# A change to a kernel

A Trainium2 kernel in raw Bass. Each change is traced through the code before it is run; then its result is given, and at the end why.

## The inputs

From the reference program:

~~~python
kernel_name = 'mk_macaron_d1_jaxref_r8_867f2d'
_drawn_inputs = setup_inputs
def setup_inputs(seed: int=0):
    np.random.seed(seed)
    _w = jnp.asarray
    def _L0_attn_setup():
        import jax, jax.numpy as jnp
        import numpy as np
        B, L, D = (2, 256, 128)
        H, HD = (16, 64)
        LD = 32
        key = jax.random.key(seed)
        ks = jax.random.split(key, 6)
        s = lambda fan_in: 1.0 / np.sqrt(fan_in)
        x_bld = jax.random.normal(ks[0], (B, L, D), dtype=jnp.float32)
        Wq = jax.random.normal(ks[1], (D, H, HD), dtype=jnp.float32) * s(D)
        Wkv_down = jax.random.normal(ks[2], (D, LD), dtype=jnp.float32) * s(D)
        Wk_up = jax.random.normal(ks[3], (LD, H, HD), dtype=jnp.float32) * s(LD)
        Wv_up = jax.random.normal(ks[4], (LD, H, HD), dtype=jnp.float32) * s(LD)
        Wout = jax.random.normal(ks[5], (H, HD, D), dtype=jnp.float32) * s(H * HD)
        return {'x_bld': x_bld, 'Wq': Wq, 'Wkv_down': Wkv_down, 'Wk_up': Wk_up, 'Wv_up': Wv_up, 'Wout': Wout}
    _L0_attn_in = _L0_attn_setup()
    def _L0_ffn_setup():
        import jax, jax.numpy as jnp
        import numpy as np
        INT4_QMAX = 7.0
        def simulate_quantize_int4(w):
            scale = jnp.max(jnp.abs(w)) / INT4_QMAX
            q = jnp.clip(jnp.round(w / scale), -8.0, 7.0)
            return q * scale
        key = jax.random.key(seed)
        k_x, k_w, k_bias, k_a, k_b = jax.random.split(key, 5)
        d_in, features, rank = (128, 128, 16)
        x = jax.random.normal(k_x, (4, 1024, d_in), dtype=jnp.float32)
        kernel = jax.random.normal(k_w, (d_in, features), dtype=jnp.float32)
        bias = jax.random.normal(k_bias, (features,), dtype=jnp.float32)
        a = jax.random.normal(k_a, (d_in, rank), dtype=jnp.float32) * (1.0 / np.sqrt(d_in))
        b = jax.random.normal(k_b, (rank, features), dtype=jnp.float32) * 0.01
        return {'x': x, 'kernel': kernel, 'bias': bias, 'a': a, 'b': b}
    _L0_ffn_in = _L0_ffn_setup()
    _d = {'L0_attn_x_bld': _L0_attn_in['x_bld'], 'L0_attn_Wq': _L0_attn_in['Wq'], 'L0_attn_Wkv_down': _L0_attn_in['Wkv_down'], 'L0_attn_Wk_up': _L0_attn_in['Wk_up'], 'L0_attn_Wv_up': _L0_attn_in['Wv_up'], 'L0_attn_Wout': _L0_attn_in['Wout'], 'L0_ffn_kernel': _L0_ffn_in['kernel'], 'L0_ffn_bias': _L0_ffn_in['bias'], 'L0_ffn_a': _L0_ffn_in['a'], 'L0_ffn_b': _L0_ffn_in['b']}
    _x0 = _d['L0_attn_x_bld']
    _d['L0_attn_x_bld'] = jax.random.normal(jax.random.fold_in(jax.random.key(seed), 1), (16, 512, 128), dtype=_x0.dtype)
    del _x0
    return _d
def setup_inputs(seed=0):
    import zlib
    import numpy as np
    out = dict(_drawn_inputs(seed))
    spreads = {}
    factors = {'L0_ffn_a': 8.0, 'L0_ffn_b': 8.0}
    for name, (base, spread) in spreads.items():
        noise = np.random.default_rng([zlib.crc32(name.encode()), seed]).standard_normal(out[name].shape)
        drawn = base * np.exp(spread * noise) if base else spread * noise
        out[name] = jnp.asarray(drawn.astype(out[name].dtype))
    for name, factor in factors.items():
        out[name] = (out[name] * factor).astype(out[name].dtype)
    return out
~~~

## The kernel

This version passes the check below. Parts that the changes do not touch are left out, as marked.

~~~python
from contextlib import ExitStack
import concourse.bass as bass
from concourse import mybir
F32 = mybir.dt.float32
F32R = mybir.dt.float32r
ALU = mybir.AluOpType
ACT = mybir.ActivationFunctionType
AX = mybir.AxisListType
P = 128
B, L, D = 16, 512, 128
H, HD, LD = 16, 64, 32
RANK = 16
TT = L // P
HG = P // LD
G = H // HG
# ... lines 16 to 18 left out
KS = 3 * LD
TRIO = 3
HALF_TILE = P // 2
# ... lines 22 to 33 left out
LATER = [slice(REGION * (TT - 1) + 2 * j + 2, REGION * (TT - 1) + 2 * j + 4) for j in range(TT - 1)]
PLACES = [(0, REGION, 0, 2, 2, TT), (2, REGION + 2, 0, 2, 1, TT), (REGION + 2, REGION, 0, 0, 2, TT - 1),
# ... lines 36 to 43 stand in the diff
HALF_UNITS = ([unit for p in (0, 2) for unit in (
    [(p, 7)], [(p, 6), (p, 0)], [(p, 5), (p, 1)], [(p, 4), (p, 2)],
# ... lines 46 to 54 left out
def turn_of(b, half):
    return order_of(b).index((half, None))
# ... lines 57 to 63 stand in the diff
PARTS_OF = [[None, (0, 1), (1, 1), (2, 1), (3, 1)], [None, (0, 2), (2, 2)], [None, (0, 4)], [None]]
BANKS = [(g, j, part) for g in range(G) for j, parts in enumerate(PARTS_OF) for part in parts]
SCORES = len(BANKS)
GROUP_SCORES = SCORES // G
DMA = 16
Q_DMAS = 3 * HG // 2
def wait_batch(eng, sem, t, off, per, k):
    if t * per + off * per + k > 0:
        eng.wait_ge(sem, t * per + off * per + k)
def nth(par):
    return DMA // 2, DMA - DMA // 2 * par
# ... lines 75 to 77 left out
    8, 8, 8, 10, 11, 11, 13, 14, 15, 15, 17, 18, 19, 20, 21, 23, 23, 24, 28, 28, 29, 31, 32, 33, 34, 35, 36, 37, 37,
    38, 39, 39, 40, 42, 44, 45, 45, 50]
# ... lines 80 to 86 stand in the diff
ONES_AT = [21, 34, 50, 50]
LAST_WEIGH_AT = [[10, 13, 13, 14], [21, 21, 25, 31], [33, 40, 40, 40], [42, 50, 51, 52]]
# ... lines 89 to 95 stand in the diff
SUM_AT = 4
STATS_AT = 6
LOW_AT = [14, 17, 21, 31, 34, 39]
TAIL_SUM_AT = 27
# ... lines 100 to 105 stand in the diff
ADD_AT = [[7, 9, 19], [27, 30, 30], [41, 41, 44], [45, 46, 48]]
FIRST_RSTD_AT = 28
RSTD_AT = 4
# ... lines 109 to 120 stand in the diff
OPENING_BIAS_AT = 4
LAST_ADD_AT = [[10, 22, 22], [22, 24, 25], [28, 29, 34], [40, 40, 42]]
# ... lines 123 to 138 left out
def macaron_block(nc, x, wq, wkv_down, wk_up, wv_up, wout, ffn_w, ffn_bias, ffn_a, ffn_b, out):
    ctx = ExitStack()
    with ctx:
        def sb(name, shape, dt=F32):
            return ctx.enter_context(nc.sbuf_tensor(name, shape, dt))
        def sem(name):
            return ctx.enter_context(nc.semaphore(name))
        x_tiles = x.rearrange("b (i p) d -> b p i d", p=P)
        out_tiles = out.rearrange("b (i p) d -> b p i d", p=P)
        y_sb = sb("y_sb", [P, G, L])
        y_norm = sb("y_norm", [P, G, L])
        wq_in = y_norm[:, 0:2].rearrange("p g l -> p (g l)")
# ... lines 151 to 157 stand in the diff
        centering = sb("centering", [P, P])
        ones = sb("ones", [P, P])
        neg_half = sb("neg_half", [P, TT])
        row_ones = sb("row_ones", [P, G * TT + LD])
# ... lines 162 to 170 stand in the diff
        x_in = sb("x_in", [P, 2, TT, D])
        x1 = sb("x1", [P, 2, TT, D])
        x1_back = sb("x1_back", [P, TT, D])
        x2 = sb("x2", [P, TT, D])
        x2b = sb("x2b", [P, TT, D])
        f_stats = sb("f_stats", [P, 2, TT, 6])
        f_mv = sb("f_mv", [P, 2, TT, 2])
        f_var = sb("f_var", [P, 2, TT])
        f_rstd = sb("f_rstd", [P, 2, TT])
        f_shift = sb("f_shift", [P, 2, TT])
        t_stats = sb("t_stats", [P, TT, 6])
        t_mv = sb("t_mv", [P, TT, 2])
        t_var = sb("t_var", [P, TT])
        t_rstd = sb("t_rstd", [P, TT])
        xn = sb("xn", [P, TT, D])
        x_t = sb("x_t", [P, L])
        x_high = sb("x_high", [P, L], F32R)
        x_low = sb("x_low", [P, L], F32R)
# ... lines 189 to 199 stand in the diff
        first_probs = [sb(f"first_probs{i}", [P, HG, L]) for i in range(2)]
        later_probs = [[sb(f"later_probs{j}_{i}", [P, HG, L - P * j]) for j in range(1, TT)] for i in range(2)]
        totals = [sb(f"totals{i}", [P, HG, L - P]) for i in range(2)]
        ffn_in, b_in = totals[1][:, 0, 0:D], totals[1][0:RANK, 1, 0:D]
        early = later_probs[1][0][:].rearrange("p e q -> p (e q)")
        wq_t = early[:, 0:H // 2 * D].rearrange("p (j d) -> p j d", d=D)
        wk_t = early[:, H // 2 * D:H // 2 * (D + LD)].rearrange("p (j c) -> p j c", c=LD)
# ... lines 207 to 215 left out
        ring, (aux, score0, score1, y_bank, den_bank) = banks[:RING], banks[RING:]
# ... lines 217 to 227 left out
        bias_loaded = sem("bias_loaded")
        w_loaded = sem("w_loaded")
        wkv_loaded = sem("wkv_loaded")
        late_loaded = sem("late_loaded")
        const_made = sem("const_made")
# ... lines 233 to 238 left out
        xb_made = sem("xb_made")
        f_dve = sem("f_dve")
        f_moments = sem("f_moments")
        f_pool = sem("f_pool")
        f_rstd_made = sem("f_rstd_made")
        f_normed = sem("f_normed")
        f_full = sem("f_full")
        f_free = sem("f_free")
        xh_made = sem("xh_made")
        qh_made = sem("qh_made")
        kh_made = sem("kh_made")
        low_made = sem("low_made")
        x1_saved = [sem("x1_saved0"), sem("x1_saved1")]
# ... lines 252 to 258 stand in the diff
        mask_made = sem("mask_made")
        mask_kept = sem("mask_kept")
# ... lines 261 to 263 left out
        pv_done = sem("pv_done")
# ... lines 265 to 272 left out
        x2_closed = sem("x2_closed")
        t_dve = sem("t_dve")
        t_moments = sem("t_moments")
        t_pool = sem("t_pool")
        t_rstd_made = sem("t_rstd_made")
        x2b_made = sem("x2b_made")
        x2b_begun = sem("x2b_begun")
        half_out = sem("half_out")
        t_full = sem("t_full")
        t_free = sem("t_free")
        out_stored = sem("out_stored")
        waits_passed = sem("waits_passed")
        def wait_batch_alone(eng, sem, t, off, per, k):
            wait_batch(eng, sem, t, off, per, k)
            eng.sem_inc(waits_passed, 1)
# ... lines 288 to 293 left out
        def is_first(t):
            return t == -2
        def low_by_pool(t):
            return t == -1
        def front_bank(t, u):
            own = (score0, score1, y_bank, den_bank)
            return own[u - QUERY_UNIT] if is_first(t) and QUERY_UNIT <= u < QUERY_UNIT + G else aux
# ... lines 301 to 308 left out
        def stack_head(eng, par, half, e, parts=range(3)):
            for part in parts:
                src = (q_high, q_high, q_low)[part]
                dst = q_stack[par][part * LD:(part + 1) * LD, half * PAIRS + e].rearrange("c w o q -> c (w o q)")
                eng.dma_start(dst.bitcast(F32), src[e * LD:(e + 1) * LD, half].rearrange("c w o q -> c (w o q)").bitcast(F32)
                              ).then_inc(q_stacked[half][e // 2], DMA)
        def place_keys(eng, par):
            staged = keys_staged[:].rearrange("c (b k) -> c b k", k=HALF_TILE).bitcast(F32)
            for to, step, of, of_step, at_once, count in PLACES:
                eng.dma_start(every(keys[par][0:KS].bitcast(F32), to, step, at_once, count),
                              every(staged, of, of_step, at_once, count)).then_inc(keys_landed, DMA)
        block = ctx.enter_context(nc.Block())
        @block.sync
        def _(sp):
            sp.dma_start(ffn_in, ffn_w).then_inc(ffn_loaded, DMA)
# ... lines 324 to 331 stand in the diff
            ):
                sp.dma_start(dst, src).then_inc(late_loaded, DMA)
            def one_round(t, par):
                attend, top, prep, end = stages(t)
                def place_max(half):
                    wait_batch_alone(sp, a_free, t, 1 - half, A_UNITS, turn_of(t + 1 - half, half) + 1)
                    dst = q_stack[(1 + half + par) % 2][KC:KM, half * PAIRS:(half + 1) * PAIRS]
                    sp.dma_start(dst.rearrange("o p w e q -> o (p w) (e q)").bitcast(F32),
# ... lines 340 to 349 stand in the diff
                    sp.dma_start(x1_back[:], out_tiles[t - 1]).then_inc(x1_loaded, DMA)
                if t + 3 < B:
                    wait_batch_alone(sp, f_free, t, 1, F_UNITS, 2)
                    sp.dma_start(x_in[:, 1 - par], x_tiles[t + 3]).then_inc(x_loaded[1 - par], DMA)
                if prep:
                    wait_batch_alone(sp, f_free, t, 2, F_UNITS, 2)
                    sp.dma_start(out_tiles[t + 2], x1[:, par]).then_inc(x1_saved[par], DMA)
                def stack_queries(half):
                    wait_batch_alone(sp, f_free, t, 2, F_UNITS, QUERY_UNIT + 2 * (half + 1))
                    wait_batch_alone(sp, s_full, t, 0, SCORES, SCORES // 2 * (half + 1))
                    if low_by_pool(t):
                        sp.wait_ge(low_made, 2 + G // 2 * (half + 1))
# ... lines 362 to 366 left out
                if is_first(t):
                    sp.wait_ge(f_free, KEYS_UNIT + 1)
# ... lines 369 to 375 left out
                if end:
                    first = 0
                    if not attend:
                        first = TT // 2
# ... lines 380 to 396 left out
        def _(pool):
# ... lines 398 to 450 left out
            def one_round(t, par):
                attend, top, prep, end = stages(t)
# ... lines 453 to 482 left out
                def add_probs(off, g, j):
# ... lines 484 to 489 left out
                    nc.gpsimd.tensor_tensor(total, first_probs[g % 2][:, :, P:] if j == 1 else total, probs_of(g, j)[:],
                                            ALU.add).then_inc(added, 1)
                def scale_y(g):
# ... lines 493 to 495 left out
                    nc.gpsimd.tensor_tensor(y_norm[:, g, :], y_sb[:, g, :], y_norm[:, g, :], ALU.mult).then_inc(y_normed, 1)
                def take_low(n):
                    pool.wait_ge(f_free, F_UNITS + n + 3)
                    if n > 0:
                        pool.wait_ge(low_made, n)
                    if n == 0:
                        pool.wait_ge(xh_made, 2)
                        nc.gpsimd.tensor_tensor(x_low[:], x_copy, x_high[:].bitcast(F32), ALU.subtract).then_inc(low_made, 1)
                    elif n == 1:
                        pool.wait_ge(kh_made, 2)
                        low = keys_staged[LD:2 * LD, :]
                        nc.gpsimd.tensor_tensor(low, keys_copy, low.bitcast(F32), ALU.subtract).then_inc(low_made, 1)
                    else:
                        g = n - 2
# ... lines 510 to 515 stand in the diff
                            take_low(n)
                    if is_first(t) and u == 0:
# ... lines 518 to 526 left out
                    for off, there in ((-1, end), (0, attend)):
                        for g in range(G):
                            for j in range(1, TT):
                                if there and (t + off < B - 1 or g < POOL_GROUPS) and u - SCORES * off == add_at(t + off, g, j):
                                    add_probs(off, g, j)
                    if prep and u == rstd_at:
                        second_rstd()
# ... lines 534 to 563 stand in the diff
            for dst, src in ((a_in[:], ffn_a), (b_in, ffn_b)):
                act.dma_start(dst, src).then_inc(ffn_loaded, DMA)
# ... lines 566 to 568 left out
            ):
                act.dma_start(dst, src).then_inc(w_loaded, DMA)
            def mask_queries(i, g):
                heads = q_stack[i][KS:KC, 2 * g:2 * (g + 1)].rearrange("r p w e q -> r (p w e) q")
                nc.scalar.activation(heads, mask_q[:, None, :].broadcast_to([MASK_ROWS, HG * SUB, HALF_TILE]),
                                     ACT.Copy).then_inc(mask_kept, 1)
            def keep_transposed(half):
# ... lines 576 to 579 left out
                nc.scalar.activation(wk_t[:, js, :].rearrange("p j c -> p (j c)"), k_bank[:, 0:HG * LD],
                                     ACT.Copy).then_inc(w_act, 1)
# ... lines 582 to 584 left out
            def one_round(t, par):
                attend, top, prep, end = stages(t)
# ... lines 587 to 611 left out
                def front_copy(n):
# ... lines 613 to 619 left out
                    elif n == 2:
                        nc.scalar.activation(x_high[:], front_bank(t, n)[:], ACT.Copy).then_inc(xh_made, 1)
                        if low_by_pool(t):
                            nc.scalar.activation(x_copy, front_bank(t, n)[:], ACT.Copy).then_inc(f_free, 1)
                    elif QUERY_UNIT <= n < QUERY_UNIT + G:
                        g = n - QUERY_UNIT
                        for stacked in q_stacked[g // 2]:
                            wait_batch(act, stacked, t, 2, Q_DMAS * DMA, 0)
                        nc.scalar.activation(q_high[:, g // 2, :, g % 2, :],
                                             front_bank(t, n)[:].rearrange("p (w q) -> p w q", q=HALF_TILE),
                                             ACT.Copy).then_inc(qh_made, 1)
                        if low_by_pool(t):
                            nc.scalar.activation(y_sb[:, g], front_bank(t, n)[:], ACT.Copy).then_inc(f_free, 1)
                        if is_first(t) and g == G - 1:
                            act.wait_ge(qh_made, 2)
                            for e in range(PAIRS // 2):
                                stack_head(act, par, 0, e, range(2))
                    elif n == KEYS_UNIT:
                        wait_batch(act, keys_landed, t, 2, len(PLACES) * DMA, 0)
# ... lines 639 to 654 stand in the diff
                    if attend:
                        exp(u)
                    for i in range(TT):
                        if prep and u == norm_at[i]:
                            normalise(i)
                    if is_first(t) and u == norm_at[TT - 1]:
# ... lines 661 to 667 left out
        def _(pe):
# ... lines 669 to 671 left out
            pe.wait_ge(const_made, 2)
            warm(WARM[0])
            pe.wait_ge(ffn_loaded, 3 * DMA)
            pe.wait_ge(const_made, 5)
# ... lines 676 to 703 left out
            def transpose_values():
                pe.wait_ge(late_loaded, 2 * DMA)
                for j in range(H // 2):
                    last = nc.tensor.transpose(ring[2][:, j * LD:(j + 1) * LD], wv_in[:, j * P:(j + 1) * P],
                                               identity[0:LD, 0:LD])
                last.then_inc(w_pe, 1)
            def value_products():
                pe.wait_ge(w_dve, 8)
                for j in range(H // 2):
                    for odd, o_bank in enumerate(ring[0:2]):
                        rows = slice(odd * HD, (odd + 1) * HD)
                        e, g = (2 * j + odd) % HG, (2 * j + odd) // HG
                        last = nc.tensor.matmul(o_bank[e * LD:(e + 1) * LD, g * D:(g + 1) * D], wv_t[rows, j, :],
                                                wout_in[rows, j, :], start=True, stop=True)
                last.then_inc(w_pe, 1)
            def one_round(t, par):
                attend, top, prep, end = stages(t)
                front_at = OPENING_FRONT_AT if t < 0 else FRONT_AT
                def score(u):
                    g, j, part = BANKS[u]
                    n, bank = L - P * j, score_bank(t, u)
# ... lines 725 to 756 left out
                        last = row_sums(-1, g, i, of[:, :, (i - j) * P:(i - j + 1) * P], start=False, stop=(j == TT - 1))
                    return last
# ... lines 759 to 765 stand in the diff
                    if j == 0:
                        row_sums(off, g, 0, first_probs[g % 2][:, :, 0:P], start=(g == 0), stop=False)
                        wait_batch(pe, y_free, t, off, G, g)
                    if direct_sums(t + off, g):
                        last = last_sums(g, j)
# ... lines 771 to 777 stand in the diff
                    if t == B:
# ... lines 779 to 784 left out
                def max_unit(off, v):
                    half, unit = order_of(t + off)[v]
                    bank = max_bank(t + off, v)
                    wait_batch(pe, a_free, t, off, A_UNITS, v - RING + 1)
                    if unit is None:
                        wait_batch(pe, max_made, t, off, 2, half + 1)
                        nc.tensor.transpose(bank[0:MAX_ROWS, 0:P], maxima[:, half].rearrange("q p w -> q (p w)"),
                                            identity[:]).then_inc(a_full, 1)
                        return
                    if unit in (HALF_UNITS[0], HALF_UNITS[PAIR_UNITS]):
                        wait_batch(pe, q_stacked[half][HALF_UNITS.index(unit) // PAIR_UNITS], t, off, Q_DMAS * DMA, Q_DMAS * DMA)
                    if v == 0:
                        wait_batch(pe, keys_landed, t, off, len(PLACES) * DMA, len(PLACES) * DMA)
# ... lines 798 to 809 left out
                def front_unit(u):
                    bank = front_bank(t, u)
# ... lines 812 to 815 left out
                    if is_first(t) and u == KEYS_UNIT:
                        pe.wait_ge(w_dve, 5)
                    if is_first(t) and QUERY_UNIT <= u < QUERY_UNIT + G:
                        pe.wait_ge(w_dve, 6 + (u - QUERY_UNIT) // 2)
# ... lines 820 to 827 stand in the diff
                    if u in (0, 2):
                        if u == 0:
                            wait_batch(pe, x_loaded[par], t, 2, *nth(par))
                        for i in range(TT):
                            if u == 2:
                                wait_batch(pe, f_normed, t, 2, TT, i + 1)
                            of = xn[:, i, :] if u else x_in[:, par, i, :]
                            last = nc.tensor.transpose(bank[:, i * P:(i + 1) * P], of, identity[:])
                    elif u == 1:
# ... lines 837 to 845 stand in the diff
                                         for w in (query_high, query_low))
# ... lines 847 to 856 stand in the diff
                        nc.tensor.matmul(score0[:, 0:P], identity[:], identity[:], start=True, stop=True)
                def tail_waits(u):
                    wait_batch(pe, t_free, t, -1, T_UNITS, u)
                    if prep:
                        turns = sum(at < (PROJECT_AT[0], *TAIL_AT)[u] for at in front_at)
                        wait_batch(pe, f_free, t, 2, F_UNITS, turns)
                    elif u == 0:
                        pe.wait_ge(f_free, F_UNITS * B)
                def stay_busy(n):
                    pe.wait_ge(exp_done, B * SCORES)
                    for _ in range(n):
                        nc.tensor.matmul(score1[:, 0:L // 2], identity[:], w_out[:, 0:2, :], start=True, stop=True)
                def stay_busy_by_columns(n):
                    pe.wait_ge(exp_done, B * SCORES)
# ... lines 871 to 904 left out
                for u in range(SCORES):
# ... lines 906 to 918 left out
                    for off, there in ((-1, end), (0, attend)):
                        for g in range(G):
                            if there and not direct_sums(t + off, g) and u - SCORES * off == ones_at(t + off, g):
                                weigh_ones(off, g)
                    for i in range(TT):
                        if end and u == PROJECT_AT[i]:
                            project_out(i)
                    if end and u in TAIL_AT:
# ... lines 927 to 939 stand in the diff
                        query_products(0)
                    if is_first(t) and u == front_at[2]:
# ... lines 942 to 944 left out
        def _(dve):
            dve.wait_ge(ffn_loaded, 3 * DMA)
# ... lines 947 to 956 left out
            dve.wait_ge(x_loaded[0], DMA)
            for i in range(TT):
                last = nc.vector.bn_stats(f_stats[:, 0, i, :], x_in[:, 0, i, :])
            last.then_inc(f_dve, 1)
# ... lines 961 to 970 left out
            nc.vector.tensor_tensor(quant[:, 1], score0[:, 0:D], quant[:, 0], ALU.add).then_inc(w_dve, 1)
            dve.wait_ge(w_pe, 3)
            nc.vector.tensor_scalar(w_ffn[:], score1[:, 0:D], 0.5, None, ALU.mult).then_inc(w_dve, 1)
# ... lines 974 to 984 left out
            def keep_values():
                dve.wait_ge(w_pe, 8)
                nc.vector.tensor_copy(wv_t[:].rearrange("p j c -> p (j c)"), ring[2][:, 0:H // 2 * LD]).then_inc(w_dve, 1)
                dve.wait_ge(w_pe, 9)
                for odd, o_bank in enumerate(ring[0:2]):
                    for e in (odd, odd + 2):
                        rows = slice(e * LD, (e + 1) * LD)
# ... lines 992 to 1002 stand in the diff
                attend, top, prep, end = stages(t)
# ... lines 1004 to 1009 stand in the diff
                        last = nc.vector.bn_stats(stats[:, i, :], src[:, i, :])
                    last.then_inc(chain, 1)
                def moments(stats, mv, chain, per, k, off, done):
                    wait_batch_alone(dve, chain, t, off, per, k)
                    for i in range(TT):
                        last = nc.vector.bn_aggr(mv[:, i, :], stats[:, i, :])
                    last.then_inc(done, 1)
                def max_unit(off, v):
                    half, unit = order_of(t + off)[v]
                    bank = max_bank(t + off, v)
                    wait_batch(dve, a_full, t, off, A_UNITS, v + 1)
                    if unit is None:
                        wait_batch(dve, max_landed[half], t, off, DMA, 0)
                        nc.vector.tensor_scalar(max_t[half][:], bank[0:MAX_ROWS, 0:P], -1.0, None, ALU.mult).then_inc(a_free, 1)
# ... lines 1024 to 1061 left out
                def closing():
                    invert()
                    wait_batch_alone(dve, den_free, t, -1, 1, 1)
                    for i in range(TT):
# ... lines 1066 to 1069 left out
                        if i % 2:
                            wait_batch(dve, den_made, t, -1, G, i + 1)
                            wait_batch(dve, y_free, t, -1, G, G)
                            nc.vector.tensor_tensor(y_norm[:, :, tile], y_sb[:, :, tile], y_norm[:, :, tile],
                                                    ALU.mult).then_inc(y_closed, 1)
                    wait_batch(dve, x1_loaded, t, -1, DMA, DMA)
                    for i in range(TT - 1):
                        dve.wait_ge(out_full, i + 1)
                        nc.vector.tensor_tensor(x2[:, i, :], out_tile(t, i), x1_back[:, i, :],
                                                ALU.add).then_inc(x2_closed, 1)
                    for i in range(TT - 1):
                        dve.wait_ge(x2_closed, i + 1)
                        nc.vector.bn_stats(t_stats[:, i, :], x2[:, i, :])
                    wait_batch(dve, t_full, t, -1, T_UNITS, 1)
                    nc.vector.tensor_tensor(x2[:, TT - 1, :], out_tile(t, TT - 1), x1_back[:, TT - 1, :],
                                            ALU.add).then_inc(t_free, 1)
# ... lines 1086 to 1135 stand in the diff
                        for v in range(A_UNITS):
# ... lines 1137 to 1154 stand in the diff
                        spread(SPREAD_AT.index(u))
                    if end and not attend and u == INVERT_AT:
                        closing()
                    for off, there in ((-1, end), (0, attend)):
# ... lines 1159 to 1184 left out
~~~

## The check

Each version is built for the chip and then run in the instruction-level simulator with its race detector on. The run must end, and the outputs must be finite and agree with the reference within bounds. A version can fail by a data race, a semaphore race, a deadlock, NaN or inf, wrong values, a read of memory that it has not written, or a refusal by the build. The simulator fills memory that was never written with NaN and refuses most reads of bytes that still belong to an earlier tile.

## Change 1, to the kernel above

~~~diff
--- before.py
+++ after.py
@@ -36,8 +36,9 @@
           (2 * REGION + 4, REGION, 2, 0, 2, TT - 2), (3 * REGION + 6, REGION, 4, 0, 2, TT - 3)]
 MASK_CHAIN = TRIO + 2 + 2 + TRIO + 1 + 2 + 1
 MASK_STEPS = MASK_CHAIN + 2 * 4
-F_UNITS = 9
+F_UNITS = 8
 HALF = H // 2
+LATS = 3
 RING = 3
 PAIRS = HALF // 2
 MAX_ROWS = PAIRS * SUB
@@ -57,7 +58,6 @@
 def last_of(b, half):
     return max(v for v, (of, unit) in enumerate(order_of(b)) if of == half and unit)
 KEYS_UNIT, QUERY_UNIT = 3, 4
-LATENT_UNIT = QUERY_UNIT + G
 T_UNITS = 3
 EARLY_MASKS = 2
 STEPS = G * TT
@@ -80,7 +80,7 @@
 FIRST_MAX_AT = [
     4, 4, 4, 4, 6, 11, 11, 12, 12, 12, 12, 16, 16, 18, 18, 19, 19, 19, 23, 23, 25, 25, 28, 32, 34, 34, 36, 36, 39,
     40, 40, 41, 42, 44, 45, 46, 46, 50]
-FRONT_AT = [1, 4, 12, 16, 19, 30, 33, 37, 41]
+FRONT_AT = [1, 4, 12, 16, 19, 30, 33, 37]
 PROJECT_AT = [21, 22, 25, 27]
 TAIL_AT = [35, 43]
 WEIGH_AT = [[9, 9, 9, 13], [17, 21, 21, 21], [32, 34, 34, 34], [47, 50, 50, 50]]
@@ -89,7 +89,7 @@
 LAST_ONES_AT = [33, 40, 49, 54]
 assert all(a <= b for at in (MAX_AT, FIRST_MAX_AT) for a, b in zip(at, [*at[1:], MAX_AT[0] + SCORES]))
 MASK_AT = [23, 31, 36, 37]
-FRONT_ACT_AT = [3, 7, 13, 17, 20, 31, 34, 38, 42]
+FRONT_ACT_AT = [3, 7, 13, 17, 20, 31, 34, 38]
 NORM_AT = [9, 9, 9, 9]
 TAIL_ACT_AT = 36
 READ_AT = [16, 30, 37, 50]
@@ -100,6 +100,7 @@
 TAIL_STATS_AT = 28
 OUT_AT = 43
 NEXT_STATS_AT = 21
+TURN_AT = 17
 INVERT_AT = 6
 SPREAD_AT = [8, 9, 14, 18]
 SCALE_AT = [14, 15, 22, 22]
@@ -109,12 +110,14 @@
 TAIL_RSTD_AT = 34
 BIAS_AT = 1
 TAIL_BIAS_AT = 30
-OPENING_FRONT_AT = [0, 2, 6, 13, 18, 19, 27, 36, 41]
-OPENING_FRONT_ACT_AT = [0, 9, 22, 30, 32, 35, 37, 40, 41]
+OPENING_FRONT_AT = [0, 2, 6, 13, 18, 19, 27, 36]
+OPENING_FRONT_ACT_AT = [0, 9, 22, 30, 32, 35, 37, 40]
 OPENING_NORM_AT = [8, 12, 13, 14]
 OPENING_SUM_AT = 1
 OPENING_STATS_AT = 3
 OPENING_LOW_AT = [25, 26, 27, 30, 37, 38]
+OPENING_TURN_AT = 26
+VALUES_AT = 41
 OPENING_NEXT_STATS_AT = 24
 OPENING_FIRST_RSTD_AT = 40
 OPENING_RSTD_AT = 7
@@ -151,7 +154,7 @@
         wout_in = y_norm[:, 2:4].rearrange("p g (e o) -> p (g e) o", o=D)
         wk_in = y_sb[0:LD, 0:2].rearrange("p g l -> p (g l)")
         wv_in = y_sb[0:LD, 2:4].rearrange("p g l -> p (g l)")
-        wkv3 = sb("wkv3", [P, 3, LD])
+        wkv4 = sb("wkv4", [P, HG, LD])
         a_in = sb("a_in", [P, RANK])
         half_bias = sb("half_bias", [P, D])
         identity = sb("identity", [P, P])
@@ -162,9 +165,8 @@
         a_t = sb("a_t", [RANK, P])
         query_high = sb("query_high", [P, H // 2, 2, LD], F32R)
         query_low = sb("query_low", [P, H // 2, 2, LD], F32R)
-        wkv_high = sb("wkv_high", [P, KS], F32R)
-        wkv_low = sb("wkv_low", [P, KS], F32R)
-        pair_sum = sb("pair_sum", [2 * LD, LD], F32R)
+        wkv_high = sb("wkv_high", [P, P], F32R)
+        wkv_low = sb("wkv_low", [P, P], F32R)
         w_out = sb("w_out", [P, G, D])
         w_ffn = sb("w_ffn", [P, D])
         absmax = sb("absmax", [P, 4])
@@ -189,11 +191,10 @@
         x2_t = sb("x2_t", [P, L])
         q_high = sb("q_high", [P, G // 2, SUB, 2, HALF_TILE], F32R)
         q_low = sb("q_low", [P, G // 2, SUB, 2, HALF_TILE], F32R)
-        lat_staged = sb("lat_staged", [P, TT, LD])
         keys_staged = sb("keys_staged", [KS, L], F32R)
         q_stack = [sb(f"q_stack{i}", [KM, H // 2, SUB, 2, HALF_TILE], F32R) for i in range(2)]
         keys = [sb(f"keys{i}", [KM, STRIPS, HALF_TILE], F32R) for i in range(2)]
-        lat = [sb(f"lat{i}", [P, TT, LD]) for i in range(2)]
+        lat = [sb(f"lat{i}", [P, TT, LD]) for i in range(LATS)]
         maxima = sb("maxima", [P, 2, PAIRS, SUB])
         strip_max = sb("strip_max", [P, 2, 3, PAIRS, SUB])
         max_t = [sb(f"max_t{i}", [MAX_ROWS, P], F32R) for i in range(2)]
@@ -252,7 +253,7 @@
         x1_loaded = sem("x1_loaded")
         q_stacked = [[sem(f"q_stacked{half}{pair}") for pair in range(2)] for half in range(2)]
         keys_landed = sem("keys_landed")
-        lat_landed = sem("lat_landed")
+        lat_turned = sem("lat_turned")
         a_full = sem("a_full")
         a_free = sem("a_free")
         max_made = sem("max_made")
@@ -324,8 +325,7 @@
             sp.dma_start(x_in[:, 0], x_tiles[0]).then_inc(x_loaded[0], DMA)
             bias = ffn_bias.rearrange("(o f) -> o f", o=1).broadcast_to([P, D])
             sp.dma_start(half_bias[:], bias).then_inc(bias_loaded, DMA)
-            for copy in range(3):
-                sp.dma_start(wkv3[:, copy, :], wkv_down).then_inc(wkv_loaded, DMA)
+            sp.dma_start(wkv4[:], wkv_down[:, None, :].broadcast_to([P, HG, LD])).then_inc(wkv_loaded, DMA)
             for dst, src in (
                 (wv_in[:], wv_up.rearrange("c h k -> c (h k)")),
                 (wout_in[:], wout.rearrange("(g e) k o -> (e k) g o", e=2)),
@@ -340,10 +340,6 @@
                                  max_t[half][:].bitcast(F32)).then_inc(max_landed[half], DMA)
                 if attend:
                     place_max(1)
-                if top:
-                    wait_batch_alone(sp, f_free, t, 1, F_UNITS, 9)
-                    wait_batch_alone(sp, pv_done, t, -1, STEPS, STEPS)
-                    sp.dma_start(lat[1 - par][:], lat_staged[:]).then_inc(lat_landed, DMA)
                 if end:
                     wait_batch_alone(sp, x1_saved[1 - par], t, -1, *nth(1 - par))
                     wait_batch_alone(sp, t_free, t, -2, T_UNITS, 1)
@@ -510,6 +506,27 @@
                         pool.wait_ge(qh_made, G + g + 1)
                         nc.gpsimd.tensor_tensor(q_low[:, g // 2, :, g % 2, :], y_sb[:, g].rearrange("p (w q) -> p w q", q=HALF_TILE),
                                                 q_high[:, g // 2, :, g % 2, :].bitcast(F32), ALU.subtract).then_inc(low_made, 1)
+                def halve_bias():
+                    pool.wait_ge(bias_loaded, DMA)
+                    nc.gpsimd.tensor_scalar(half_bias[:], half_bias[:], 0.5, None, ALU.mult).then_inc(const_made, 1)
+                    pool.wait_ge(const_made, 7)
+                def add_bias():
+                    wait_batch(pool, f_full, t, 2, F_UNITS, 1)
+                    nc.gpsimd.tensor_tensor(x_in[:, par], x_in[:, par], half_bias[:, None, :].broadcast_to([P, TT, D]),
+                                            ALU.add).then_inc(xb_made, 1)
+                def tail_bias():
+                    first = 0
+                    if not attend:
+                        first = TT - 1
+                        pool.wait_ge(x2_closed, first)
+                        wait_batch(pool, out_stored, t, -1, DMA, 0)
+                        nc.gpsimd.tensor_tensor(x2b[:, 0:first], x2[:, 0:first],
+                                                half_bias[:, None, :].broadcast_to([P, first, D]), ALU.add).then_inc(x2b_begun, 1)
+                        pool.wait_ge(x2b_begun, 1)
+                    wait_batch(pool, t_free, t, -1, T_UNITS, 1)
+                    wait_batch(pool, out_stored, t, -1, DMA, 0)
+                    nc.gpsimd.tensor_tensor(x2b[:, first:], x2[:, first:], half_bias[:, None, :].broadcast_to([P, TT - first, D]),
+                                            ALU.add).then_inc(x2b_made, 1)
                 for u in range(SCORES):
                     for n, at in enumerate(OPENING_LOW_AT):
                         if low_by_pool(t) and u == at:
@@ -534,30 +551,15 @@
                     if end and u == TAIL_RSTD_AT:
                         tail_rstd()
                     if is_first(t) and u == 0:
-                        pool.wait_ge(bias_loaded, DMA)
-                        nc.gpsimd.tensor_scalar(half_bias[:], half_bias[:], 0.5, None, ALU.mult).then_inc(const_made, 1)
-                        pool.wait_ge(const_made, 7)
+                        halve_bias()
                     if prep and u == bias_at:
-                        wait_batch(pool, f_full, t, 2, F_UNITS, 1)
-                        nc.gpsimd.tensor_tensor(x_in[:, par], x_in[:, par], half_bias[:, None, :].broadcast_to([P, TT, D]),
-                                                ALU.add).then_inc(xb_made, 1)
+                        add_bias()
                     if is_first(t) and u == rstd_at:
                         mask_keys()
                         place_masks()
                         select_rows()
                     if end and u == TAIL_BIAS_AT:
-                        first = 0
-                        if not attend:
-                            first = TT - 1
-                            pool.wait_ge(x2_closed, first)
-                            wait_batch(pool, out_stored, t, -1, DMA, 0)
-                            nc.gpsimd.tensor_tensor(x2b[:, 0:first], x2[:, 0:first],
-                                                    half_bias[:, None, :].broadcast_to([P, first, D]), ALU.add).then_inc(x2b_begun, 1)
-                            pool.wait_ge(x2b_begun, 1)
-                        wait_batch(pool, t_free, t, -1, T_UNITS, 1)
-                        wait_batch(pool, out_stored, t, -1, DMA, 0)
-                        nc.gpsimd.tensor_tensor(x2b[:, first:], x2[:, first:], half_bias[:, None, :].broadcast_to([P, TT - first, D]),
-                                                ALU.add).then_inc(x2b_made, 1)
+                        tail_bias()
             rounds(pool, one_round)
         @block.scalar
         def _(act):
@@ -639,16 +641,14 @@
                         nc.scalar.activation(keys_staged[:], front_bank(t, n)[0:KS, :], ACT.Copy).then_inc(kh_made, 1)
                         if low_by_pool(t):
                             nc.scalar.activation(keys_copy, front_bank(t, n)[LD:2 * LD, :], ACT.Copy).then_inc(f_free, 1)
-                    elif n == LATENT_UNIT:
-                        wait_batch(act, lat_landed, t, 2, DMA, 0)
-                        nc.scalar.activation(lat_staged[:].rearrange("p i c -> p (i c)"), front_bank(t, n)[:, 0:TT * LD],
-                                             ACT.Copy).then_inc(f_free, 1)
+                def tail_copy():
+                    wait_batch(act, t_full, t, -1, T_UNITS, 2)
+                    nc.scalar.activation(x2_t[:], aux[:], ACT.Copy).then_inc(t_free, 1)
                 for u in range(SCORES):
                     if t == -1 and u in MASK_AT:
                         mask_queries(1, MASK_AT.index(u))
                     if end and u == TAIL_ACT_AT:
-                        wait_batch(act, t_full, t, -1, T_UNITS, 2)
-                        nc.scalar.activation(x2_t[:], aux[:], ACT.Copy).then_inc(t_free, 1)
+                        tail_copy()
                     for n, at in enumerate(front_act_at):
                         if prep and n != 1 and u == at:
                             front_copy(n)
@@ -759,7 +759,7 @@
                 def weigh_latents(off, g, j):
                     wait_batch(pe, exp_done, t, off, SCORES, scores_by(g * TT + j))
                     if g == 0 and j == 0:
-                        wait_batch(pe, lat_landed, t, off, DMA, DMA)
+                        wait_batch(pe, lat_turned, t, off, 1, 1)
                         wait_batch(pe, den_free, t, off, 1, 0)
                         if t + off == 0:
                             pe.wait_ge(ones_made, 1)
@@ -771,7 +771,7 @@
                         if j == TT - 1:
                             last.then_inc(den_done, 1)
                     for e in range(HG):
-                        last = nc.tensor.matmul(y_bank[e * LD:(e + 1) * LD, j * P:L], lat[(par + off) % 2][:, j, :],
+                        last = nc.tensor.matmul(y_bank[e * LD:(e + 1) * LD, j * P:L], lat[(t + off) % LATS][:, j, :],
                                                 probs_of(g, j)[:, e, 0:L - P * j], start=(j == 0), stop=(j == TT - 1))
                     last.then_inc(pv_done, 1)
                 def weigh_ones(off, g):
@@ -820,8 +820,10 @@
                         pe.wait_ge(f_free, KEYS_UNIT)
                     else:
                         wait_batch(pe, f_free, t, 2, F_UNITS, u)
-                    if low_by_pool(t) and KEYS_UNIT <= u <= LATENT_UNIT:
-                        pe.wait_ge(low_made, 2 if u == LATENT_UNIT else 1)
+                    if u == KEYS_UNIT + 1:
+                        wait_batch(pe, lat_turned, t, 2, 1, 1)
+                    if low_by_pool(t) and u >= KEYS_UNIT:
+                        pe.wait_ge(low_made, 1)
                     if end:
                         turns = sum(at <= front_at[u] for at in (PROJECT_AT[-1], *TAIL_AT))
                         wait_batch(pe, t_free, t, -1, T_UNITS, turns)
@@ -837,9 +839,9 @@
                         for i in range(TT):
                             last = nc.tensor.matmul(bank[:, i * D:(i + 1) * D], x_t[:, i * P:(i + 1) * P], w_ffn[:],
                                                     start=True, stop=True)
-                    elif u < LATENT_UNIT:
+                    else:
                         if u == KEYS_UNIT:
-                            out, high, low = bank[0:KS, :], wkv_high[:], wkv_low[:]
+                            out, high, low = bank[:], wkv_high[:], wkv_low[:]
                         else:
                             out, g = bank[:], u - QUERY_UNIT
                             high, low = (w[:, 2 * g:2 * (g + 1)].rearrange("p j e c -> p (j e c)")
@@ -847,10 +849,6 @@
                         nc.tensor.matmul(out, low, x_high[:], start=True, stop=False)
                         nc.tensor.matmul(out, high, x_high[:], start=False, stop=False)
                         last = nc.tensor.matmul(out, high, x_low[:], start=False, stop=True)
-                    else:
-                        for i in range(TT):
-                            last = nc.tensor.matmul(bank[:, i * LD:(i + 1) * LD], keys_staged[0:2 * LD, i * P:(i + 1) * P],
-                                                    pair_sum[:], start=True, stop=True)
                     last.then_inc(f_full, 1)
                 def keep_awake(n):
                     for _ in range(n):
@@ -927,13 +925,12 @@
                         tail_unit(1 + TAIL_AT.index(u))
                     if prep and u in front_at:
                         if t == -1 and u == front_at[0]:
-                            pe.wait_ge(f_free, LATENT_UNIT)
+                            pe.wait_ge(f_free, F_UNITS)
                             keep_awake(AWAKE)
-                        if is_first(t) and u == front_at[LATENT_UNIT]:
-                            transpose_values()
                         front_unit(front_at.index(u))
-                        if is_first(t) and u == front_at[LATENT_UNIT]:
-                            value_products()
+                    if is_first(t) and u == VALUES_AT:
+                        transpose_values()
+                        value_products()
                     if is_first(t) and u == front_at[1]:
                         for half in range(2):
                             transpose_weights(half)
@@ -992,11 +989,8 @@
                         last = nc.vector.tensor_copy(w_out[rows].rearrange("p g o -> p (g o)"), o_bank[rows, :])
                 last.then_inc(w_dve, 1)
             def split_keys():
-                dve.wait_ge(wkv_loaded, 3 * DMA)
-                dve.wait_ge(const_made, 5)
-                nc.vector.tensor_copy(pair_sum[0:LD], identity[0:LD, 0:LD])
-                nc.vector.tensor_copy(pair_sum[LD:2 * LD], identity[LD:2 * LD, LD:2 * LD])
-                kv = wkv3[:].rearrange("p r c -> p (r c)")
+                dve.wait_ge(wkv_loaded, DMA)
+                kv = wkv4[:].rearrange("p r c -> p (r c)")
                 link(nc.vector.tensor_copy(wkv_high[:], kv))
                 nc.vector.tensor_tensor(wkv_low[:], kv, wkv_high[:].bitcast(F32), ALU.subtract).then_inc(w_dve, 1)
             def one_round(t, par):
@@ -1004,6 +998,7 @@
                 sum_at = OPENING_SUM_AT if t < 0 else SUM_AT
                 stats_at = OPENING_STATS_AT if t < 0 else STATS_AT
                 low_at = OPENING_LOW_AT if t < 0 else LOW_AT
+                turn_at = OPENING_TURN_AT if is_first(t) else TURN_AT
                 next_stats_at = OPENING_NEXT_STATS_AT if t < 0 else NEXT_STATS_AT
                 def statistics(src, stats, chain):
                     for i in range(TT):
@@ -1086,50 +1081,77 @@
                     wait_batch(dve, t_free, t, -1, T_UNITS, 1)
                     nc.vector.bn_stats(t_stats[:, TT - 1, :], x2[:, TT - 1, :]).then_inc(t_dve, 1)
                     moments(t_stats, t_mv, t_dve, 1, 1, -1, t_moments)
-                for u in range(SCORES):
-                    if prep and u == sum_at:
-                        wait_batch(dve, f_full, t, 2, F_UNITS, 2)
-                        wait_batch(dve, xb_made, t, 2, 1, 1)
-                        wait_batch(dve, x1_saved[par], t, 0, *nth(par))
-                        wait_batch(dve, f_rstd_made, t, 2, 2, 1)
-                        for i in range(TT):
-                            last = nc.vector.scalar_tensor_tensor(x1[:, par, i, :], aux[:, i * P:(i + 1) * P],
-                                                                  f_rstd[:, 0, i:i + 1], x_in[:, par, i, :],
-                                                                  ALU.mult, ALU.add)
-                        last.then_inc(f_free, 1)
-                    if attend and end and u == TAIL_SUM_AT:
-                        wait_batch(dve, t_full, t, -1, T_UNITS, 1)
-                        wait_batch(dve, x1_loaded, t, -1, DMA, DMA)
-                        nc.vector.tensor_tensor(x2[:].rearrange("p i d -> p (i d)"), aux[:],
-                                                x1_back[:].rearrange("p i d -> p (i d)"), ALU.add).then_inc(t_free, 1)
-                    if end and u == OUT_AT:
-                        wait_batch(dve, t_full, t, -1, T_UNITS, 3)
-                        wait_batch(dve, x2b_made, t, -1, 1, 1)
-                        wait_batch(dve, t_rstd_made, t, -1, 1, 1)
-                        for i in range(TT):
-                            last = nc.vector.scalar_tensor_tensor(x2b[:, i, :], aux[:, i * P:(i + 1) * P],
-                                                                  t_rstd[:, i:i + 1], x2b[:, i, :], ALU.mult, ALU.add)
-                            if not attend and i == TT // 2 - 1:
-                                last.then_inc(half_out, 1)
-                        last.then_inc(t_free, 1)
-                    if prep and not low_by_pool(t) and u == low_at[0]:
+                def add_front():
+                    wait_batch(dve, f_full, t, 2, F_UNITS, 2)
+                    wait_batch(dve, xb_made, t, 2, 1, 1)
+                    wait_batch(dve, x1_saved[par], t, 0, *nth(par))
+                    wait_batch(dve, f_rstd_made, t, 2, 2, 1)
+                    for i in range(TT):
+                        last = nc.vector.scalar_tensor_tensor(x1[:, par, i, :], aux[:, i * P:(i + 1) * P],
+                                                              f_rstd[:, 0, i:i + 1], x_in[:, par, i, :],
+                                                              ALU.mult, ALU.add)
+                    last.then_inc(f_free, 1)
+                def add_tail():
+                    wait_batch(dve, t_full, t, -1, T_UNITS, 1)
+                    wait_batch(dve, x1_loaded, t, -1, DMA, DMA)
+                    nc.vector.tensor_tensor(x2[:].rearrange("p i d -> p (i d)"), aux[:],
+                                            x1_back[:].rearrange("p i d -> p (i d)"), ALU.add).then_inc(t_free, 1)
+                def make_out():
+                    wait_batch(dve, t_full, t, -1, T_UNITS, 3)
+                    wait_batch(dve, x2b_made, t, -1, 1, 1)
+                    wait_batch(dve, t_rstd_made, t, -1, 1, 1)
+                    for i in range(TT):
+                        last = nc.vector.scalar_tensor_tensor(x2b[:, i, :], aux[:, i * P:(i + 1) * P],
+                                                              t_rstd[:, i:i + 1], x2b[:, i, :], ALU.mult, ALU.add)
+                        if not attend and i == TT // 2 - 1:
+                            last.then_inc(half_out, 1)
+                    last.then_inc(t_free, 1)
+                def take_low(n):
+                    if n == 0:
                         wait_batch(dve, xh_made, t, 2, 1, 1)
                         nc.vector.tensor_tensor(x_low[:], front_bank(t, 2)[:], x_high[:].bitcast(F32),
                                                 ALU.subtract).then_inc(f_free, 1)
-                    if prep and not low_by_pool(t) and u == low_at[1]:
+                    elif n == 1:
                         wait_batch(dve, kh_made, t, 2, 1, 1)
                         low = keys_staged[LD:2 * LD, :]
                         nc.vector.tensor_tensor(low, front_bank(t, KEYS_UNIT)[LD:2 * LD, :], low.bitcast(F32),
                                                 ALU.subtract).then_inc(f_free, 1)
                         if is_first(t):
                             keep_queries(1)
-                    for g in range(G):
-                        if prep and not low_by_pool(t) and u == low_at[2 + g]:
-                            wait_batch(dve, qh_made, t, 2, G, g + 1)
-                            nc.vector.tensor_tensor(q_low[:, g // 2, :, g % 2, :],
-                                                    front_bank(t, QUERY_UNIT + g)[:].rearrange("p (w q) -> p w q", q=HALF_TILE),
-                                                    q_high[:, g // 2, :, g % 2, :].bitcast(F32),
-                                                    ALU.subtract).then_inc(f_free, 1)
+                    else:
+                        g = n - 2
+                        wait_batch(dve, qh_made, t, 2, G, g + 1)
+                        nc.vector.tensor_tensor(q_low[:, g // 2, :, g % 2, :],
+                                                front_bank(t, QUERY_UNIT + g)[:].rearrange("p (w q) -> p w q", q=HALF_TILE),
+                                                q_high[:, g // 2, :, g % 2, :].bitcast(F32),
+                                                ALU.subtract).then_inc(f_free, 1)
+                def turn_latents():
+                    wait_batch(dve, f_full, t, 2, F_UNITS, KEYS_UNIT + 1)
+                    wait_batch(dve, pv_done, t, -1, STEPS, STEPS)
+                    for e in range(HG):
+                        turned = front_bank(t, KEYS_UNIT)[e * LD:(e + 1) * LD].rearrange("c (i f q) -> c i f q", f=HG, q=LD)
+                        last = nc.vector.transpose(lat[(t + 2) % LATS][e * LD:(e + 1) * LD], turned[:, :, e, :])
+                    last.then_inc(lat_turned, 1)
+                def front_stats():
+                    wait_batch(dve, f_free, t, 2, F_UNITS, 2)
+                    statistics(x1[:, par], f_stats[:, 1], f_dve)
+                    moments(f_stats[:, 1], f_mv[:, 1], f_dve, 2, 2, 2, f_moments)
+                def tail_stats():
+                    wait_batch(dve, t_free, t, -1, T_UNITS, 1)
+                    statistics(x2, t_stats, t_dve)
+                    moments(t_stats, t_mv, t_dve, 1, 1, -1, t_moments)
+                for u in range(SCORES):
+                    if prep and u == sum_at:
+                        add_front()
+                    if attend and end and u == TAIL_SUM_AT:
+                        add_tail()
+                    if end and u == OUT_AT:
+                        make_out()
+                    for n in range(2 + G):
+                        if prep and not low_by_pool(t) and u == low_at[n]:
+                            take_low(n)
+                    if prep and u == turn_at:
+                        turn_latents()
                     if is_first(t) and u == low_at[-1]:
                         keep_values()
                     for off, there in ((0, attend), (1, top)):
@@ -1137,18 +1159,14 @@
                             if there and u + SCORES * (1 - off) == max_at(t + off)[v]:
                                 max_unit(off, v)
                     if prep and u == stats_at:
-                        wait_batch(dve, f_free, t, 2, F_UNITS, 2)
-                        statistics(x1[:, par], f_stats[:, 1], f_dve)
-                        moments(f_stats[:, 1], f_mv[:, 1], f_dve, 2, 2, 2, f_moments)
+                        front_stats()
                     if t + 3 < B and u == next_stats_at:
                         next_statistics()
                     if is_first(t) and u == stats_at:
                         split_keys()
                         keep_queries(0)
                     if attend and end and u == TAIL_STATS_AT:
-                        wait_batch(dve, t_free, t, -1, T_UNITS, 1)
-                        statistics(x2, t_stats, t_dve)
-                        moments(t_stats, t_mv, t_dve, 1, 1, -1, t_moments)
+                        tail_stats()
                     if attend and end and u == INVERT_AT:
                         invert()
                     if attend and end and u in SPREAD_AT:
~~~

### Trace

1. Hunks in order.
- `F_UNITS` goes 9 to 8 (stride of `f_full`, `f_free`); `LATS = 3` is new; `LATENT_UNIT` is removed.
- `FRONT_AT`, `FRONT_ACT_AT` and both opening lists lose their ninth entry; `TURN_AT = 17`, `OPENING_TURN_AT = 26`, `VALUES_AT = 41` are new.
- `wkv3` becomes `wkv4` [128, 4, 32]; `wkv_high`, `wkv_low` widen to [128, 128]; `pair_sum`, `lat_staged` go; `lat` has three buffers.
- `lat_landed` becomes `lat_turned`.
- SP: one broadcast DMA fills `wkv4`; the `lat` DMA goes with its waits on `f_free` and `pv_done`.
- Pool: three bias blocks move into functions.
- ScalarE: the latent copy goes with its `lat_landed` wait and `f_free` increment; `tail_copy` is a move.
- PE: `weigh_latents` waits on `lat_turned`, reads `lat[(t + off) % LATS]`; unit 4 waits on `lat_turned`; the `low_made` wait is always 1; the keys unit writes all of `bank[:]`; the latent matmuls go; value products move to `VALUES_AT`.
- DVE: `split_keys` waits for one DMA; blocks move into functions; `turn_latents` is new: four `nc.vector.transpose` from the keys bank into `lat`.

2. Counts. `f_free` per batch: ScalarE unit 0 (line left out), `add_front`, then six low steps, 8 in all, equal to `F_UNITS`. `f_full`: eight units. Pool `take_low` waits `F_UNITS + n + 3`, 11 to 16, the ScalarE copies of units 2 to 7 at t = -1. `pe.wait_ge(f_free, F_UNITS)` is 8, the old value of `LATENT_UNIT`. `wkv_loaded` has one DMA, waited at 16. `lat_turned` rises once per prep round: t + 3 after round t. `weigh_latents` for batch b waits b + 1, raised in round b - 2. The counts agree.

3. Values and operands. Does `lat` hold token-major latents? All four 32-row blocks of the bank hold the latent c by token, since `wkv4` repeats `wkv_down` four times. With `"c (i f q)"`, f = 4, q = 32, i = 4, `turned[:, :, e, :]` on partitions 32e.. picks tokens i·128 + 32e + q, shape [32, 4, 32]. The Trainium skill, VectorE: DVE Perf Modes, gives the DVE transpose as independent 32×32 blocks, so `lat[32e + q, i, c]` receives token i·128 + 32e + q. Source and destination share the quadrant, one PSUM input, fp32. The DMA source repeats with 128-byte rows and each destination element is named once. `wkv_high` is written by `split_keys` before PE's `w_dve >= 5`. SBUF: `wkv4` +128 B, the two splits +256 B, `pair_sum` -128 B, `lat_staged` -512 B, third `lat` +512 B: net +256 B; the total cannot be formed.

4. Reuse of `lat`. Round t writes slot (t + 2) % 3, last held by batch t - 1. `wait_batch(dve, pv_done, t, -1, STEPS, STEPS)` is 16t: no wait at t = -2, -1, 0 (slots 0, 1, 2, fresh); t = 1 waits 16 for slot 0; t = 13 waits 208 for slot 0, batch 12. The readers are complete before the write. Can this deadlock? Batch t - 1's last weigh steps sit at positions up to 52; `SCORES` = 4·(5+3+2+1) = 44, so they issue by u = 8 of round t, before PE unit 4 at u = 19. No cycle appears in the printed lines.

5. Writes to the keys bank after the turn. `front_bank(t, 3)` is `aux`. For t ≥ -1 unit 4 overwrites `aux` and waits `lat_turned >= t + 3`. Tail writers: `PROJECT_AT[0]` = 21 waits turns = 5 of `f_free`, which needs unit 4 first; closed through that chain.

6. Two readers of `aux` after unit 3. ScalarE reads `front_bank(t, n)[0:KS, :]` (quadrants 0 to 2) and raises `kh_made`; DVE `turn_latents` reads quadrants 0 to 3 and waits only on `f_full` and `pv_done`. The Trainium skill, PSUM — Partial Sum Buffer, states that two engines on one bank × quadrant collide, reads against reads included. Is the pair ordered?
- t ≥ 0: `LOW_AT[1]` = 17 = `TURN_AT`. The loop `for n in range(2 + G)` comes first, so `take_low(1)` with `wait_batch(dve, kh_made, t, 2, 1, 1)` precedes `turn_latents` on the DVE queue. ScalarE's single read is complete. Closed, t = 0 (kh_made 3) to t = 13 (16).
- t = -2: `low_by_pool` is false, `OPENING_LOW_AT[1]` = 26 = `OPENING_TURN_AT`; the same order holds with kh_made 1.
- t = -1: `turn_at = OPENING_TURN_AT if is_first(t) else TURN_AT` gives 17. `not low_by_pool(t)` is false, so DVE runs no `take_low` and waits on no `kh_made`. The waits are `f_full >= -8 + 16 + 4 = 12` and `pv_done` at -16, skipped. ScalarE reads `aux` twice at its u = 30: the `keys_staged` copy (kh_made 2) and the `keys_copy` copy (f_free 12). Both engines are released by unit 3's completion, f_full 12.

7. Does an indirect chain order them at t = -1? DVE after ScalarE: before u = 17 DVE waits on f_free 10 (`front_stats`), f_rstd, and `a_full` in `max_unit(1, v)`. That fires when `u == max_at(0)[v]`; with `FIRST_MAX_AT` the units before u = 17 sit at 16 or lower on PE too. None reaches kh_made 2 or f_free 12; PE first waits f_free 12 at unit 4, u = 18, and signals DVE only later. ScalarE after DVE: `front_copy(3)` waits `keys_landed` and, in lines left out, its bank wait; no ScalarE hunk adds `lat_turned`, and that name is new, so unprinted lines cannot hold it. Earlier ScalarE work (normalise, unit 2 copies, masks) precedes unit 3 and cannot depend on the turn. The pair is unordered: ScalarE and DVE on `aux`, quadrants 0 to 2.

8. Deadlock at t = -1? Unit 3 on PE (u = 13) needs f_free 11 and low_made 1, from ScalarE u = 22 and Pool; those need f_normed and DVE moments at u = 3, before 17. The masks at u = 23 come after. DVE reaches its turn and is released.

9. Removed waits. The old `low_made >= 2` guarded PE's read of `keys_staged`, now gone; SP still waits `low_made, 2 + G // 2 * (half + 1)` in `stack_queries`; the `place_keys` call is left out. The value products at t = -2 stay at u = 41, with `keep_values` at DVE u = 38 waiting `w_pe` 8 and 9; `w_dve` 8 follows the first copy, as before. The removed SP waits guarded only the `lat` DMA. The moved functions keep their bodies.

10. Forecast. Counts, layout and slot reuse close. The one open fault is at t = -1: `turn_latents` reads `aux` with no order against ScalarE's two copies of the keys unit, on every schedule, since the missing edge is structural. Values would be right in simulation, so the outcome rests on the race detector treating the read pair as a PSUM bank conflict, as the skill describes it. Expected first failure: a data race on the `aux` bank in round t = -1. A build refusal of the PSUM-source transpose is the lesser possibility.

Verdict before the run: it fails with a data race (chance of passing: 22 in 100).

### Result

The version failed with a data race.

~~~text
PsumBankConflict: PSUM bank conflict (core 0): DVE READ(bank3) and the earlier Activation READ(bank3) both use PSUM bank 3, partitions 0-31, and nothing orders them: the earlier instruction is Activation instruction #36 and engine DVE is only synchronized with Activation instructions through #34.
Prior Instruction I-2268 : ACT Activation wait:S[keys_landed]>=80 out=[dt.float32r@keys_staged_set:[[512, 96], [1, 512]]] in=[dt.float32@bank3_set:[[512, 96], [1, 512]], 0, 1, 0] func=ActivationFunctionType.Copy  update:S[kh_made]++1
Current Instruction I-12322 : DVE StreamTranspose wait:S[f_full]>=12 out=[dt.float32@lat1_set:[[128, 32], [1, 128]]] in=[dt.float32@bank3_set:[[512, 32], [128, 4], [1, 32]]] 
~~~

## Trying a fix

Steps 6 and 7 found it: bank3 is `aux`; I-2268 is ScalarE's `keys_staged` copy, I-12322 the `turn_latents` transpose waiting only `f_full` 12 at t = -1. A wait on `lat_turned` 2 before both ScalarE copies orders them without delaying DVE.

~~~diff
--- before.py
+++ after.py
@@ -639,4 +639,6 @@
                     elif n == KEYS_UNIT:
                         wait_batch(act, keys_landed, t, 2, len(PLACES) * DMA, 0)
+                        if low_by_pool(t):
+                            wait_batch(act, lat_turned, t, 2, 1, 1)
                         nc.scalar.activation(keys_staged[:], front_bank(t, n)[0:KS, :], ACT.Copy).then_inc(kh_made, 1)
                         if low_by_pool(t):
~~~

At t = -1 the wait is for 2, raised by the last of four transposes, so both copies follow every DVE read. The turn stands at u = 17 and needs only unit 3; ScalarE copies at u = 30, so no cycle appears. Round 0's increment needs PE work that follows these copies. Other rounds keep their `kh_made` order and no space changes. The remaining risk is a second fault hidden by the first. Chance of passing: 82 in 100.

The patched version passed the check.

The run confirms that `lat_turned` 2 removes the reported conflict and that the added wait does not deadlock in the simulator; the patched version was not run on a chip. It cures the fault, because both ScalarE copies now follow the turn. The forecast's "needs only unit 3" leaves out DVE's earlier queue work, such as `front_stats`.

## Why change 1 failed

The deciding rule is in the Trainium skill, PSUM — Partial Sum Buffer: two engines may not use one bank × quadrant at once, even when both only read. In the original kernel DVE did not read the keys unit in this round; Pool worked from `keys_copy` in SBUF.

On a chip, reads that overlap in time would raise `PSUM_COLLISION` (status 1004) and mostly return wrong data, by that page; not run.

The trace in hindsight. Step 6 decided it, and step 7 excluded indirect ordering. The first message settles step 10's doubts: the detector flags a read against a read, and the build accepts the PSUM-source transpose. The patched version keeps the transpose, the slot scheme and the removed waits, which supports steps 3, 4 and 9 in the simulator. Its wait also orders the `keys_copy` read that step 6 named. Left-out lines underlay step 2 (unit 0's `f_free` increment), step 4 (weigh dispatch), step 7 (ScalarE's bank wait) and step 9 (`place_keys`, `w_dve` 8). Step 10's "Values would be right in simulation" is not shown by the failing version's run.

To carry over. When a change adds a VectorE reader to a PSUM bank and 32-partition quadrant that ScalarE also reads, check that the two engines' reads are ordered one way or the other, and not only that each follows the matmul. Repeat the check in every special-cased round, since a wait borrowed from a neighbouring block vanishes where that block is skipped.
